# A change to a kernel

A Trainium2 kernel in raw Bass. Each change is traced through the code before it is run; then its result is given, and at the end why.

## The inputs

From the reference program:

~~~python
kernel_name = 'mk_xattn_ffn_d2_seqx_r8_c8e7ea'
~~~

The reference program's inputs, by name, type and shape:

~~~text
x: float32 [8, 128, 256]
ctx_2048: float32 [8, 128, 256]
L0_xattn_ssm_kernel: float32 [16, 256]
L0_xattn_D: float32 [16]
L0_ffn_Wr: float32 [256, 8]
L0_ffn_Wg: float32 [8, 256, 256]
L0_ffn_Wu: float32 [8, 256, 256]
L0_ffn_Wd: float32 [8, 256, 256]
L1_xattn_theta_w: float32 [64, 128]
L1_xattn_theta_b: float32 [64]
L1_xattn_phi_w: float32 [64, 128]
L1_xattn_phi_b: float32 [64]
L1_xattn_g_w: float32 [64, 128]
L1_xattn_g_b: float32 [64]
L1_xattn_ln_gamma: float32 [64, 256]
L1_xattn_ln_beta: float32 [64, 256]
L1_xattn_out_w: float32 [128, 64]
L1_xattn_out_b: float32 [128]
L1_ffn_gate_w: float32 [32, 256]
L1_ffn_w11: float32 [32, 128, 256]
L1_ffn_w33: float32 [32, 128, 256]
L1_ffn_w22: float32 [32, 256, 128]
L1_ffn_sw1: float32 [256, 256]
L1_ffn_sw2: float32 [256, 256]
L1_ffn_sw3: float32 [256, 256]
~~~

## The kernel

This version passes the check below. Parts that the changes do not touch are left out, as marked.

~~~python
from contextlib import ExitStack
import concourse.bass as bass
from concourse import mybir
P = 128
B, S, D = 8, 128, 256
TOK = B * S
KB = D // P
HALF = TOK // 2
HEADS, HD = 16, 8
PAIRS = HD * HD
KPAD = P - 1 + D + 1
UP_W = 2 * D
LAT = 64
E0, UNITS0 = 8, 16
E1, UNITS1 = 32, 34
GROUPS, GSIZE, TOPG, TOPK1 = 8, 4, 4, 6
ROUTE_SCALE = 2.5
SWIGLU_LIMIT = 7.0
EPS = 1e-5
CHUNK, TILES = 256, 2
TOPK = (2, TOPK1)
EXPERTS = (E0, E1)
UPE = (2, 1)
MAXC = tuple(-(-(TOK * k // CHUNK + e) * u // 4) * 4 // u for k, e, u in zip(TOPK, EXPERTS, UPE))
BASEC = (0, MAXC[0])
ROW = D + 4
NOWHERE = 1 << 24
LOWEST = -3.0e38
TAKEN = 9.0
PAD = -5.0
def build(nc, x_d, ctx_d, ctxr_d, filt_d, skip_d, wr_d, up0_d, down0_d, theta_d, theta_b_d, phi_d, phi_b_d, g_d, g_b_d,
          gamma_d, beta_d, outw_d, outb_d, gate_d, up1_d, down1_d, out_d, filt_s, rows_s, y0_s, y1_s):
    f32, f32r, i32 = mybir.dt.float32, mybir.dt.float32r, mybir.dt.int32
    ACT = mybir.ActivationFunctionType
    ALU = mybir.AluOpType
    AX = mybir.AxisListType
    def view(t, offset, dims):
        base = t[:]
        return bass.AP(base.tensor, base.offset + offset, [list(base.ap[0])] + [list(d) for d in dims])
    with ExitStack() as stack:
        def sb(name, shape, dt=f32):
            return stack.enter_context(nc.sbuf_tensor(name, shape, dt))
        def sem(name):
            return stack.enter_context(nc.semaphore(name))
# ... lines 45 to 47 left out
        ident = sb("ident", [P, P])
# ... lines 49 to 62 left out
        down_raw = [sb(f"down_raw{i}", [P, D]) for i in range(4)]
        w_hi = [sb(f"w_hi{i}", [P, UP_W], f32r) for i in range(2)]
        w_lo = [sb(f"w_lo{i}", [P, UP_W], f32r) for i in range(2)]
# ... lines 66 to 92 left out
        before = sb("before", [P, P])
# ... lines 94 to 104 left out
        empty = sb("empty", [P, ROW])
# ... lines 106 to 132 left out
        def scoped(name, shape, dt=f32):
            return scope.enter_context(nc.sbuf_tensor(name, shape, dt))
# ... lines 135 to 146 left out
        scope.close()
        silu_g = [scoped(f"silu_g{i}", [P, HALF]) for i in range(2)]
        hid = [scoped(f"hid{i}", [P, HALF]) for i in range(2)]
        clip = [scoped(f"clip{i}", [P, TILES * P]) for i in range(2)]
        hidT = [scoped(f"hidT{i}", [P, TILES * P]) for i in range(2)]
        rowbuf = [scoped(f"rowbuf{i}", [P, TILES, ROW]) for i in range(4)]
        meta = [scoped(f"meta{i}", [P, TILES, 2]) for i in range(4)]
        held = [scoped(f"held{i}", [P, TILES], i32) for i in range(4)]
        place = [scoped(f"place{i}", [P, TILES], i32) for i in range(4)]
        xT_hi = [scoped(f"xT_hi{i}", [P, TILES, KB, P], f32r) for i in range(2)]
        xT_lo = [scoped(f"xT_lo{i}", [P, TILES, KB, P], f32r) for i in range(2)]
        y_sb = [scoped(f"y_sb{i}", [P, TILES, D]) for i in range(4)]
        bank = [stack.enter_context(nc.psum_tensor(f"bank{i}", [P, 512], f32)) for i in range(8)]
        x_in, filt_in, skip_in, ctx_in, par_in, rw_in = (sem(n) for n in (
# ... lines 161 to 175 left out
        rows_init, init_made, ids_made = sem("rows_init"), sem("init_made"), sem("ids_made")
# ... lines 177 to 181 left out
        class Ffn:
            def __init__(self, n):
                self.up_in = [sem(f"up_in{n}_{i}") for i in range(4)]
                self.down_in = [sem(f"down_in{n}_{i}") for i in range(4)]
                self.rows_in = [sem(f"rows_in{n}_{i}") for i in range(4)]
                self.sent = [sem(f"sent{n}_{i}") for i in range(4)]
                for name in ("w_hi_made", "w_split", "xT_turned", "x_hi_made", "x_split", "up_done", "silu_made",
                             "clipped", "hid_made", "hidT_turned", "hidT_copied", "down_done", "y_made", "ticked"):
                    self.__dict__[name] = sem(f"{name}{n}")
        ffns = [Ffn(0), Ffn(1)]
        th_done, th_copied, ph_done, ph_copied, gx_done, gx_copied = (sem(n) for n in (
            "th_done", "th_copied", "ph_done", "ph_copied", "gx_done", "gx_copied"))
# ... lines 194 to 203 left out
        MAXT = [MAXC[n] * UPE[n] // 4 for n in range(2)]
        MINT = [EXPERTS[n] * UPE[n] // 4 for n in range(2)]
        def step_slot(i, r, ahead):
            return (r + ahead) % 4, i + (r + ahead) // 4
        def chunk_of(n, i, r, ahead):
            t = r + ahead
            if UPE[n] == 1:
                return 4 * i + t, True, True, t % 4, i + t // 4
            return 2 * i + t // 2, t % 2 == 0, t % 2 == 1, (t // 2) % 2, i + t // 4
        def run_steps(eng, n, step, more):
            peeled = UPE[n]
            for i in range(peeled):
                for r in range(4):
                    step(i, r, i == 0, False)
            with eng.Fori(peeled, more + (MINT[n] - 1)) as i:
                for r in range(4):
                    step(i, r, False, False)
            for r in range(4):
                step(more + (MINT[n] - 1), r, False, True)
        def is_zero(count):
            return isinstance(count, int) and count == 0
        def load_turns(eng, n):
            eng.wait_ge(table_made, n + 1)
            more = eng.value_load(more_i[n][0:1, 0:1], min_val=0, max_val=MAXT[n] - MINT[n])
            return more + MINT[n], more
        X_ATT0, X_FFN0, X_ATT1, X_END = 4, 8, 12, 20
        @block.sync
        def _(sp):
# ... lines 232 to 238 left out
            def load_toeplitz(h, slot):
                src = bass.AP(filt_s.tensor, filt_s.offset + h * KPAD, [[1, P], [1, D]])
                sp.dma_start(toep[slot][:], src).then_inc(toep_in[slot], 16)
            load_toeplitz(0, 0)
            load_toeplitz(1, 1)
            sp.dma_start(ctx_sb[:], ctx_d.rearrange("b s d -> s b d")).then_inc(ctx_in, 16)
            INIT = (MAXC[0] + MAXC[1]) // (HEADS // 2)
            assert INIT * (HEADS // 2) == MAXC[0] + MAXC[1]
            rows_v = rows_s.rearrange("(c t p) w -> p (c t) w", t=TILES, p=P)
            def empty_rows(i):
                sp.dma_start(rows_v[:, bass.ds(i * INIT * TILES, INIT * TILES)],
                             empty[:].unsqueeze(1).to_broadcast([P, INIT * TILES, ROW])).then_inc(rows_init, 16)
            sp.wait_ge(init_made, 1)
            empty_rows(0)
            with sp.Fori(1, HEADS // 2) as i:
                for slot in range(2):
                    sp.wait_ge(conv_done, 2 * i + slot - 1)
                    load_toeplitz(2 * i + slot, slot)
                empty_rows(i)
            for n in range(2):
                f, upe = ffns[n], UPE[n]
                if n == 1:
                    for u in range(2):
                        sp.dma_start(up_raw[u][:], up1_d[E1 + u]).then_inc(s_up_in, 16)
                        sp.dma_start(down_raw[u][:], down1_d[E1 + u]).then_inc(s_up_in, 16)
                turns, more = load_turns(sp, n)
                sp.wait_ge(rows_sent, 16 * B * (TOPK[0] + n * TOPK[1]))
                if n == 1:
                    sp.wait_ge(s_w_split, 2)
                    sp.wait_ge(s_down, 4)
                rows = rows_s.rearrange("(c t p) w -> c p t w", t=TILES, p=P)
                def unit(i, r, ahead):
                    c = chunk_of(n, i, r, ahead)[0]
                    e = sp.value_load(expert_i[n][0:1, bass.ds(c, 1)], min_val=0, max_val=EXPERTS[n] - 1)
                    return e * upe + (r + ahead) % upe
                def up_of(i, r, ahead):
                    return up_d[n][bass.ds(unit(i, r, ahead), 1)].squeeze(0)
                def down_of(i, r):
                    return down_d[n][bass.ds(unit(i, r, 0), 1)].squeeze(0)
                def rows_of(i, r, ahead):
                    return rows[bass.ds(BASEC[n] + chunk_of(n, i, r, ahead)[0], 1)].squeeze(0)
                def load(dst, src, done):
                    sp.dma_start(dst[:], src).then_inc(done, 16)
                for r in range(2):
                    if r < 2 // upe:
                        load(rowbuf[r], rows_of(0, r * upe, 0), f.rows_in[r])
                    load(up_raw[r], up_of(0, r, 0), f.up_in[r])
                def step(i, r, first, last):
                    s = 4 * i + r
                    down_src = down_of(i, r)
                    if not (last and r >= 2):
                        c, first_unit, _, cslot, _ = chunk_of(n, i, r, 2)
                        slot, _ = step_slot(i, r, 2)
                        up_src, rows_src = up_of(i, r, 2), rows_of(i, r, 2)
                        if not first:
                            sp.wait_ge(f.w_split, s - 1)
                            sp.wait_ge(f.x_split, c - (3 if upe == 1 else 1))
                        elif r >= 2:
                            sp.wait_ge(f.w_split, r - 1)
                            if upe == 1:
                                sp.wait_ge(f.x_split, r - 1)
                            else:
                                sp.wait_ge(f.x_split, 1)
                        if first_unit:
                            load(rowbuf[cslot], rows_src, f.rows_in[cslot])
                        load(up_raw[slot], up_src, f.up_in[slot])
                    if not first:
                        sp.wait_ge(f.down_done, s - 3)
                    load(down_raw[r], down_src, f.down_in[r])
# ... lines 308 to 322 left out
        def _(pool):
# ... lines 324 to 331 left out
            def products(h, slot):
                for blk in range(KB):
                    rows = ctxr_sb[:, blk].rearrange("p b (h j) -> p b h j", j=HD)[:, :, bass.ds(h, 1), :]\
                        .rearrange("p b o j -> p b (o j)")
                    k = rows.unsqueeze(3).to_broadcast([P, B, HD, HD])
                    v = rows.unsqueeze(2).to_broadcast([P, B, HD, HD])
                    last = nc.gpsimd.tensor_tensor(
                        kv[slot][:, blk].rearrange("p (b i j) -> p b i j", i=HD, j=HD), k, v, ALU.mult)
                last.then_inc(kv_made, 1)
            products(0, 0)
            products(1, 1)
            with pool.Fori(1, HEADS // 2) as i:
                for slot in range(2):
                    pool.wait_ge(conv_done, 2 * i + slot - 1)
                    products(2 * i + slot, slot)
            nc.gpsimd.memset(ones[:], 1.0).then_inc(ids_made, 1)
            nc.gpsimd.memset(upto[:], 1.0).then_inc(ids_made, 1)
            pool.wait_ge(ids_made, 3)
            nc.gpsimd.affine_select(out=before[:], in_=ones[:], compare_op=ALU.is_gt, fill=0.0, base=0,
                                    pattern=[[1, P]], channel_multiplier=-1)
# ... lines 352 to 358 left out
            nc.gpsimd.memset(avg[:], 1.0 / LAT).then_inc(consts_made, 1)
            for n in range(2):
                f = ffns[n]
                pool.wait_ge(rows_init, 16 * (HEADS // 2))
                for k in range(TOPK[n]):
                    pool.wait_ge(slots_made, n * TOPK[0] + k + 1)
                    for b in range(B):
                        if k == 0:
                            pool.wait_ge(h_staged, n * B + b + 1)
                        nc.gpsimd.indirect_dma_start(
                            out=rows_s, out_offset=bass.IndirectOffsetOnAxis(ap=slot_i[:, k, b:b + 1], axis=0),
                            in_=staged[:, b, k, :], in_offset=None).then_inc(rows_sent, 16)
                turns, more = load_turns(pool, n)
                def send(i, r, ahead):
                    c, _, last_unit, slot, _ = chunk_of(n, i, r, ahead)
                    if not last_unit:
                        return
                    if not is_zero(c):
                        pool.wait_ge(f.ticked, c)
                    pool.wait_ge(f.y_made, c + 1)
                    nc.gpsimd.tensor_tensor(tick[:], ident[0:1, 0:1], ident[0:1, 0:1], ALU.mult).then_inc(f.ticked, 1)
                    for t in range(TILES):
                        nc.gpsimd.indirect_dma_start(
                            out=y_s[n], out_offset=bass.IndirectOffsetOnAxis(ap=place[slot][:, t:t + 1], axis=0),
                            in_=y_sb[slot][:, t, :], in_offset=None, bounds_check=TOPK[n] * TOK - 1,
                            oob_is_err=False).then_inc(f.sent[slot], 16)
                def step(i, r, first, last):
                    if not (first and r < 3):
                        send(i, r, -3)
                run_steps(pool, n, step, more)
                for r in range(3):
                    send(turns, r, -3)
                if n == 0:
                    pool.wait_ge(normed, 3 * B)
                    pool.wait_ge(ctx_in, 16)
                    nc.gpsimd.tensor_tensor(x_sb[:], x_sb[:], ctx_sb[:], ALU.add).then_inc(ctx_added, 1)
                    for c in range(4):
                        pool.wait_ge(zg_made, c + 1)
                        chunk = tx[:, 2 * c:2 * c + 2]
                        nc.gpsimd.tensor_tensor(chunk, chunk, beta_sb[:].unsqueeze(1).to_broadcast([LAT, 2, D]),
                                                ALU.add).then_inc(zb_made, 1)
        @block.scalar
        def _(act):
# ... lines 402 to 409 left out
            def sqrt_of_var(k):
                act.wait_ge(var_ready, k + 1)
                nc.scalar.activation(std[:], veps[:], ACT.Sqrt).then_inc(std_ready, 1)
            sqrt_of_var(0)
            act.wait_ge(rw_in, 32)
            for n, w in enumerate((wr_sb, gate_sb)):
                nc.scalar.activation(rw[n][:, :, 0:EXPERTS[n]], w[:], ACT.Copy).then_inc(rw_hi_made, 1)
            for c in range(4):
                act.wait_ge(q_turned, c + 1)
# ... lines 419 to 423 left out
            for n in range(2):
# ... lines 425 to 445 left out
                if n == 1:
                    act.wait_ge(s_up_in, 64)
                    for u in range(2):
                        nc.scalar.activation(w_hi[u][:], up_raw[u][:], ACT.Copy).then_inc(s_w_hi, 1)
                    for q in range(4):
                        act.wait_ge(s_g_done, q + 1)
                        nc.scalar.activation(silu_g[q % 2][:], bank[4][:], ACT.Silu).then_inc(s_silu, 1)
                    for c in range(4):
                        act.wait_ge(s_down, 4)
# ... lines 455 to 458 left out
                def high_parts(i, r, ahead):
                    c, first_unit, _, cslot, _ = chunk_of(n, i, r, ahead)
                    if first_unit:
                        act.wait_ge(f.xT_turned, c + 1)
                        par = cslot % 2
                        nc.scalar.activation(xT_hi[par][:].rearrange("p t k c -> p (t k c)"), bank[2][:], ACT.Copy)\
                            .then_inc(f.x_hi_made, 1)
                    slot, filled = step_slot(i, r, ahead)
                    act.wait_ge(f.up_in[slot], 16 * filled + 16)
                    nc.scalar.activation(w_hi[slot % 2][:], up_raw[slot][:], ACT.Copy).then_inc(f.w_hi_made, 1)
                def copy_hidT(i, r, ahead):
                    s = 4 * i + r + ahead
                    act.wait_ge(f.hidT_turned, s + 1)
                    nc.scalar.activation(hidT[(r + ahead) % 2][:], bank[3][:, 0:TILES * P], ACT.Copy)\
                        .then_inc(f.hidT_copied, 1)
                high_parts(0, 0, 0)
                high_parts(0, 1, 0)
                def step(i, r, first, last):
                    s = 4 * i + r
                    act.wait_ge(f.up_done, s + 1)
                    gates_v = bank[r % 2][:].rearrange("p (t m c) -> p t m c", t=TILES, m=2)[:, :, 0, :]
                    nc.scalar.activation(silu_g[r % 2][:, 0:TILES * P].rearrange("p (t c) -> p t c", t=TILES),
                                         gates_v, ACT.Silu).then_inc(f.silu_made, 1)
                    if not (first and r == 0):
                        copy_hidT(i, r, -1)
                    if not (last and r >= 2):
                        high_parts(i, r, 2)
                run_steps(act, n, step, more)
                copy_hidT(turns, 0, -1)
                if n == 1:
                    continue
                act.wait_ge(par_in, 160)
# ... lines 491 to 499 left out
                def exps(b):
                    act.wait_ge(max_made, b + 1)
                    if b >= 2:
                        act.wait_ge(pT_turned, b - 1)
                    for t in range(KB):
                        last = nc.scalar.activation(prob[b % 2][:, t], bank[4 + b % 2][:, t * D:(t + 1) * D], ACT.Exp,
                                                    bias=nmax[:, b, t:t + 1], accum_out=psum_row[:, b, t:t + 1])
                    last.then_inc(exp_made, 1)
                def copy_pT(b):
                    act.wait_ge(pT_turned, b + 1)
                    if b >= 2:
                        act.wait_ge(tx_done, b - 1)
                    nc.scalar.activation(probT[b % 2][:].rearrange("p k t -> p (k t)"), bank[6 + b % 2][:], ACT.Copy)\
                        .then_inc(pT_copied, 1)
                def copy_tx(b):
                    act.wait_ge(tx_done, b + 1)
                    nc.scalar.activation(tx[:, b], bank[2 + b % 2][0:LAT, 0:D], ACT.Copy).then_inc(tx_copied, 1)
                exps(0)
                for b in range(B):
# ... lines 519 to 535 left out
        def _(dve):
            count = [0]
            def link(ins):
                count[0] += 1
                ins.then_inc(dve_step, 1)
                dve.wait_ge(dve_step, count[0])
            def newton(r, s, v, t):
                link(nc.vector.reciprocal(r, s))
                link(nc.vector.tensor_tensor(t, r, r, ALU.mult))
                link(nc.vector.tensor_tensor(t, t, v, ALU.mult))
                link(nc.vector.tensor_scalar(t, t, -0.5, 1.5, ALU.mult, ALU.add))
                link(nc.vector.tensor_tensor(r, r, t, ALU.mult))
# ... lines 548 to 560 left out
            def add_banks(turned, wait, first_bank):
                for c in range(4):
                    dve.wait_ge(turned, wait + c)
                    dst = x_sb[:, 2 * c:2 * c + 2].rearrange("p b d -> p (b d)")
                    ins = nc.vector.tensor_tensor(dst, dst, bank[first_bank + c][:], ALU.add)
                    ins.then_inc(x_added, 1)
# ... lines 567 to 601 left out
            for n in range(2):
# ... lines 603 to 754 left out
                def low_parts(i, r, ahead):
                    c, first_unit, _, cslot, _ = chunk_of(n, i, r, ahead)
                    if first_unit:
                        dve.wait_ge(f.x_hi_made, c + 1)
                        par = cslot % 2
                        nc.vector.tensor_copy(meta[cslot][:], rowbuf[cslot][:, :, D:D + 2])
                        nc.vector.tensor_tensor(xT_lo[par][:].rearrange("p t k c -> p (t k c)"), bank[2][:],
                                                xT_hi[par][:].rearrange("p t k c -> p (t k c)").bitcast(f32),
                                                ALU.subtract).then_inc(f.x_split, 1)
                    slot, _ = step_slot(i, r, ahead)
                    dve.wait_ge(f.w_hi_made, 4 * i + r + ahead + 1)
                    nc.vector.tensor_tensor(w_lo[slot % 2][:], up_raw[slot][:], w_hi[slot % 2][:].bitcast(f32),
                                            ALU.subtract).then_inc(f.w_split, 1)
                def take_y(i, r, ahead):
                    c, _, last_unit, slot, filled = chunk_of(n, i, r, ahead)
                    if not last_unit:
                        return
                    dve.wait_ge(f.down_done, 4 * i + r + ahead + 1)
                    if not is_zero(filled):
                        dve.wait_ge(f.sent[slot], 32 * filled)
                    nc.vector.tensor_copy(place[slot][:], held[slot][:])
                    nc.vector.tensor_copy(y_sb[slot][:].rearrange("p t d -> p (t d)"), bank[4 + slot % 2][:])\
                        .then_inc(f.y_made, 1)
                low_parts(0, 0, 0)
                low_parts(0, 1, 0)
                def step(i, r, first, last):
                    s = 4 * i + r
                    c, _, last_unit, cslot, _ = chunk_of(n, i, r, 0)
                    dve.wait_ge(f.silu_made, s + 1)
                    up_v = bank[r % 2][:].rearrange("p (t m c) -> p t m c", t=TILES, m=2)[:, :, 1, :]
                    sg = silu_g[r % 2][:, 0:TILES * P].rearrange("p (t c) -> p t c", t=TILES)
                    if n == 0:
                        nc.vector.tensor_scalar(clip[r % 2][:], silu_g[r % 2][:, 0:TILES * P], SWIGLU_LIMIT, None, ALU.min)\
                            .then_inc(f.clipped, 1)
                        dve.wait_ge(f.clipped, s + 1)
                        sg = clip[r % 2][:].rearrange("p (t c) -> p t c", t=TILES)
                    if last_unit:
                        if upe == 1 and not first:
                            dve.wait_ge(f.y_made, s - 3)
                        nc.vector.tensor_copy(held[cslot][:], meta[cslot][:, :, 1].bitcast(i32))
                    for t in range(TILES):
                        last_ins = nc.vector.scalar_tensor_tensor(
                            out=hid[r % 2][:, t * P:(t + 1) * P], in0=sg[:, t], scalar=meta[cslot][:, t, 0:1],
                            in1=up_v[:, t], op0=ALU.mult, op1=ALU.mult)
                    last_ins.then_inc(f.hid_made, 1)
                    if not (first and r < 3):
                        take_y(i, r, -3)
                    if not (last and r >= 2):
                        low_parts(i, r, 2)
                run_steps(dve, n, step, more)
                for r in range(3):
                    take_y(turns, r, -3)
                base_k = n * TOPK[0]
                for k in range(TOPK[n]):
                    dve.wait_ge(y_in_done[k % 2], 16 * (n * TOPK[0] // 2 + k // 2 + 1))
                    if k:
                        dve.wait_ge(y_in_used, base_k + k)
                    if k < TOPK[n] - 1:
                        ins = nc.vector.tensor_tensor(x_sb[:], x_sb[:], y_in[k % 2], ALU.add)
                        ins.then_inc(y_in_used, 1)
                    else:
                        for c in range(4):
# ... lines 817 to 831 left out
                def row_max(b):
                    dve.wait_ge(sc_done, b + 1)
                    nc.vector.tensor_reduce(nmax[:, b, :], bank[4 + b % 2][:].rearrange("p (k t) -> p k t", k=KB),
                                            AX.X, ALU.max, negate=True).then_inc(max_made, 1)
                def normalise(b):
                    dve.wait_ge(exp_made, b + 1)
                    link(nc.vector.reciprocal(prec[:, b, :], psum_row[:, b, :]))
                    for t in range(KB):
                        last = nc.vector.tensor_scalar(prob[b % 2][:, t], prob[b % 2][:, t], prec[:, b, t:t + 1],
                                                       None, ALU.mult)
                    last.then_inc(prob_made, 1)
                def tx_statistics(b):
                    dve.wait_ge(tx_copied, b + 1)
                    nc.vector.bn_stats(stats2[:, b, :], tx[:, b, :]).then_inc(tx_stats, 1)
# ... lines 846 to 881 left out
        def _(pe):
# ... lines 883 to 891 left out
            def convolve(h, slot, toep_wait, free):
                pe.wait_ge(kv_made, h + 1)
                pe.wait_ge(toep_in[slot], toep_wait)
                if free is not None:
                    pe.wait_ge(prod_made, free)
                y0, y1 = bank[4 + 2 * slot][:], bank[5 + 2 * slot][:]
                near, far = toep[slot][:, 0:P], toep[slot][:, P:2 * P]
                nc.tensor.matmul(y0, near, kv[slot][:, 0], start=True, stop=True)
                nc.tensor.matmul(y1, near, kv[slot][:, 1], start=True, stop=False)
                nc.tensor.matmul(y1, far, kv[slot][:, 0], start=False, stop=True).then_inc(conv_done, 1)
# ... lines 902 to 914 left out
            def three_passes(out, w, xs, start, stop):
                (wh, wl), (xh, xl) = w, xs
                nc.tensor.matmul(out, wh, xh, start=start, stop=False)
                nc.tensor.matmul(out, wh, xl, start=False, stop=False)
                return nc.tensor.matmul(out, wl, xh, start=False, stop=stop)
            for n in range(2):
# ... lines 921 to 945 left out
                def shared_up(q):
                    u, half = q // 2, q % 2
                    pe.wait_ge(s_w_split, u + 1)
                    if q:
                        pe.wait_ge(s_hid, q)
                    cols = slice(half * HALF, (half + 1) * HALF)
                    for m, done in enumerate((s_g_done, s_u_done)):
                        for k in range(KB):
                            wc = slice((m * KB + k) * P, (m * KB + k + 1) * P)
                            last = three_passes(bank[4 + m][:], (w_hi[u][:, wc], w_lo[u][:, wc]),
                                                (hT_hi[:, k, cols], hT_lo[:, k, cols]), k == 0, k == KB - 1)
                        last.then_inc(done, 1)
                def shared_down(q):
                    u, half = q // 2, q % 2
                    pe.wait_ge(s_hid, q + 1)
                    for k in range(KB):
                        last = nc.tensor.matmul(bank[2 * k + half][:], down_raw[u][:, k * P:(k + 1) * P],
                                                hid[q % 2][:], start=(u == 0), stop=(u == 1))
                    last.then_inc(s_down, 1)
# ... lines 965 to 986 left out
                def turn_rows(i, r, ahead):
                    c, first_unit, _, slot, filled = chunk_of(n, i, r, ahead)
                    if not first_unit:
                        return
                    pe.wait_ge(f.rows_in[slot], 16 * filled + 16)
                    for t in range(TILES):
                        for k in range(KB):
                            col = (t * KB + k) * P
                            last = nc.tensor.transpose(bank[2][:, col:col + P],
                                                       rowbuf[slot][:, t, k * P:(k + 1) * P], ident[:])
                    last.then_inc(f.xT_turned, 1)
                def up(i, r, first):
                    s = 4 * i + r
                    c, _, _, cslot, _ = chunk_of(n, i, r, 0)
                    pe.wait_ge(f.w_split, s + 1)
                    pe.wait_ge(f.x_split, c + 1)
                    if not (first and r < 2):
                        pe.wait_ge(f.hid_made, s - 1)
                    par = cslot % 2
                    for t in range(TILES):
                        for k in range(KB):
                            wh, wl = (w[r % 2][:].rearrange("p (m k c) -> p m k c", m=2, k=KB)[:, :, k, :]
                                      for w in (w_hi, w_lo))
                            xh, xl = xT_hi[par][:, t, k, :], xT_lo[par][:, t, k, :]
                            last = three_passes(bank[r % 2][:, t * 2 * P:(t + 1) * 2 * P], (xh, xl), (wh, wl),
                                                k == 0, k == KB - 1)
                    last.then_inc(f.up_done, 1)
                def turn_hid(i, r, ahead, first=False):
                    s = 4 * i + r + ahead
                    pe.wait_ge(f.hid_made, s + 1)
                    if not first:
                        pe.wait_ge(f.hidT_copied, s)
                    for t in range(TILES):
                        last = nc.tensor.transpose(bank[3][:, t * P:(t + 1) * P],
                                                   hid[(r + ahead) % 2][:, t * P:(t + 1) * P], ident[:])
                    last.then_inc(f.hidT_turned, 1)
                def down(i, r, ahead, first):
                    s = 4 * i + r + ahead
                    c, first_unit, last_unit, cslot, _ = chunk_of(n, i, r, ahead)
                    slot, filled = step_slot(i, r, ahead)
                    pe.wait_ge(f.hidT_copied, s + 1)
                    pe.wait_ge(f.down_in[slot], 16 * filled + 16)
                    if upe == 1 and not first:
                        pe.wait_ge(f.y_made, s - 1)
                    for t in range(TILES):
                        last = nc.tensor.matmul(bank[4 + cslot % 2][:, t * D:(t + 1) * D],
                                                hidT[(r + ahead) % 2][:, t * P:(t + 1) * P], down_raw[slot][:],
                                                start=first_unit and t == 0, stop=last_unit and t == TILES - 1,
                                                skip_group_check=True)
                    last.then_inc(f.down_done, 1)
                turn_rows(0, 0, 0)
                if upe == 1:
                    pe.wait_ge(f.x_split, 1)
                    turn_rows(0, 1, 0)
                def step(i, r, first, last):
                    up(i, r, first)
                    if not (first and r == 0):
                        turn_hid(i, r, -1, first and r == 1)
                    if not (last and r >= 2):
                        if chunk_of(n, i, r, 2)[1]:
                            pe.wait_ge(f.x_split, chunk_of(n, i, r, 2)[0])
                        turn_rows(i, r, 2)
                    if not (first and r < 2):
                        down(i, r, -2, first)
                run_steps(pe, n, step, more)
                turn_hid(turns, 0, -1)
                down(turns, 0, -2, False)
                down(turns, 1, -2, False)
                if n == 1:
                    continue
                pe.wait_ge(par_in, 160)
# ... lines 1058 to 1077 left out
                def scores(b):
                    if b >= 2:
                        pe.wait_ge(exp_made, b - 1)
                    for t in range(KB):
                        last = nc.tensor.matmul(bank[4 + b % 2][:, t * D:(t + 1) * D], thT[:, b, t * P:(t + 1) * P],
                                                phT[:, b, :], start=True, stop=True)
                    last.then_inc(sc_done, 1)
                def turn_probs(b):
                    pe.wait_ge(prob_made, b + 1)
                    if b >= 2:
                        pe.wait_ge(pT_copied, b - 1)
                    for k in range(KB):
                        for t in range(KB):
                            col = k * D + t * P
                            last = nc.tensor.transpose(bank[6 + b % 2][:, col:col + P],
                                                       prob[b % 2][:, t, k * P:(k + 1) * P], ident[:])
                    last.then_inc(pT_turned, 1)
                def weigh(b):
                    pe.wait_ge(pT_copied, b + 1)
                    if b == 0:
                        pe.wait_ge(gx_copied, 2)
                    if b >= 2:
                        pe.wait_ge(tx_copied, b - 1)
                    for k in range(KB):
                        last = nc.tensor.matmul(bank[2 + b % 2][0:LAT, 0:D], gx[:, b, k, :], probT[b % 2][:, k, :],
                                                start=(k == 0), stop=(k == KB - 1))
                    last.then_inc(tx_done, 1)
# ... lines 1105 to 1122 left out
def kernel(x, ctx_2048, L0_xattn_ssm_kernel, L0_xattn_D, L0_ffn_Wr, L0_ffn_Wg, L0_ffn_Wu, L0_ffn_Wd,
# ... lines 1124 to 1129 left out
    def arr(a):
        return np.ascontiguousarray(np.asarray(a))
    def by_hidden(w):
        return w.reshape(-1, KB, P, P).transpose(0, 2, 1, 3).reshape(-1, P, KB * P)
    def halves(w):
        return w.reshape(-1, D, KB, P).transpose(0, 2, 1, 3).reshape(-1, D, P)
# ... lines 1136 to 1159 left out
    ins = [nc.dram_tensor(f"in_{k}", a.shape, mybir.dt.from_np(a.dtype), kind="ExternalInput").ap()
           for k, a in arrays.items()]
    out = nc.dram_tensor("out", (B, S, D), f32, kind="ExternalOutput").ap()
    scratch = [nc.dram_tensor(name, shape, f32, kind="Internal").ap() for name, shape in (
# ... lines 1164 to 1169 left out
~~~

## The check

Each version is built for the chip and then run in the instruction-level simulator with its race detector on. The run must end, and the outputs must be finite and agree with the reference within bounds. A version can fail by a data race, a semaphore race, a deadlock, NaN or inf, wrong values, a read of memory that it has not written, or a refusal by the build. The simulator fills memory that was never written with NaN and refuses most reads of bytes that still belong to an earlier tile.

## Change 1, to the kernel above

~~~diff
--- before.py
+++ after.py
@@ -147,14 +147,11 @@
         scope.close()
         silu_g = [scoped(f"silu_g{i}", [P, HALF]) for i in range(2)]
         hid = [scoped(f"hid{i}", [P, HALF]) for i in range(2)]
-        clip = [scoped(f"clip{i}", [P, TILES * P]) for i in range(2)]
-        hidT = [scoped(f"hidT{i}", [P, TILES * P]) for i in range(2)]
         rowbuf = [scoped(f"rowbuf{i}", [P, TILES, ROW]) for i in range(4)]
         meta = [scoped(f"meta{i}", [P, TILES, 2]) for i in range(4)]
-        held = [scoped(f"held{i}", [P, TILES], i32) for i in range(4)]
         place = [scoped(f"place{i}", [P, TILES], i32) for i in range(4)]
-        xT_hi = [scoped(f"xT_hi{i}", [P, TILES, KB, P], f32r) for i in range(2)]
-        xT_lo = [scoped(f"xT_lo{i}", [P, TILES, KB, P], f32r) for i in range(2)]
+        xT_hi = [scoped(f"xT_hi{i}", [P, KB, TILES * P], f32r) for i in range(2)]
+        xT_lo = [scoped(f"xT_lo{i}", [P, KB, TILES * P], f32r) for i in range(2)]
         y_sb = [scoped(f"y_sb{i}", [P, TILES, D]) for i in range(4)]
         bank = [stack.enter_context(nc.psum_tensor(f"bank{i}", [P, 512], f32)) for i in range(8)]
         x_in, filt_in, skip_in, ctx_in, par_in, rw_in = (sem(n) for n in (
@@ -185,9 +182,11 @@
                 self.down_in = [sem(f"down_in{n}_{i}") for i in range(4)]
                 self.rows_in = [sem(f"rows_in{n}_{i}") for i in range(4)]
                 self.sent = [sem(f"sent{n}_{i}") for i in range(4)]
-                for name in ("w_hi_made", "w_split", "xT_turned", "x_hi_made", "x_split", "up_done", "silu_made",
-                             "clipped", "hid_made", "hidT_turned", "hidT_copied", "down_done", "y_made", "ticked"):
-                    self.__dict__[name] = sem(f"{name}{n}")
+                (self.w_hi_made, self.w_split, self.xT_turned, self.x_hi_made, self.x_split, self.up_done,
+                 self.silu_made, self.hid_made, self.down_done, self.y_made, self.ticked) = (
+                    sem(f"{name}{n}") for name in (
+                        "w_hi_made", "w_split", "xT_turned", "x_hi_made", "x_split", "up_done", "silu_made",
+                        "hid_made", "down_done", "y_made", "ticked"))
         ffns = [Ffn(0), Ffn(1)]
         th_done, th_copied, ph_done, ph_copied, gx_done, gx_copied = (sem(n) for n in (
             "th_done", "th_copied", "ph_done", "ph_copied", "gx_done", "gx_copied"))
@@ -242,25 +241,26 @@
             load_toeplitz(0, 0)
             load_toeplitz(1, 1)
             sp.dma_start(ctx_sb[:], ctx_d.rearrange("b s d -> s b d")).then_inc(ctx_in, 16)
-            INIT = (MAXC[0] + MAXC[1]) // (HEADS // 2)
-            assert INIT * (HEADS // 2) == MAXC[0] + MAXC[1]
             rows_v = rows_s.rearrange("(c t p) w -> p (c t) w", t=TILES, p=P)
-            def empty_rows(i):
-                sp.dma_start(rows_v[:, bass.ds(i * INIT * TILES, INIT * TILES)],
-                             empty[:].unsqueeze(1).to_broadcast([P, INIT * TILES, ROW])).then_inc(rows_init, 16)
+            def empty_rows(chunk, count):
+                sp.dma_start(rows_v[:, bass.ds(chunk * TILES, count * TILES)],
+                             empty[:].unsqueeze(1).to_broadcast([P, count * TILES, ROW])).then_inc(rows_init, 16)
+            INIT = MAXC[0] // (HEADS // 2)
             sp.wait_ge(init_made, 1)
-            empty_rows(0)
+            empty_rows(0, INIT)
             with sp.Fori(1, HEADS // 2) as i:
                 for slot in range(2):
                     sp.wait_ge(conv_done, 2 * i + slot - 1)
                     load_toeplitz(2 * i + slot, slot)
-                empty_rows(i)
+                empty_rows(i * INIT, INIT)
             for n in range(2):
                 f, upe = ffns[n], UPE[n]
                 if n == 1:
                     for u in range(2):
                         sp.dma_start(up_raw[u][:], up1_d[E1 + u]).then_inc(s_up_in, 16)
                         sp.dma_start(down_raw[u][:], down1_d[E1 + u]).then_inc(s_up_in, 16)
+                    for c in range(0, MAXC[1], 8):
+                        empty_rows(BASEC[1] + c, 8)
                 turns, more = load_turns(sp, n)
                 sp.wait_ge(rows_sent, 16 * B * (TOPK[0] + n * TOPK[1]))
                 if n == 1:
@@ -359,7 +359,7 @@
             nc.gpsimd.memset(avg[:], 1.0 / LAT).then_inc(consts_made, 1)
             for n in range(2):
                 f = ffns[n]
-                pool.wait_ge(rows_init, 16 * (HEADS // 2))
+                pool.wait_ge(rows_init, 16 * (HEADS // 2 + n * MAXC[1] // 8))
                 for k in range(TOPK[n]):
                     pool.wait_ge(slots_made, n * TOPK[0] + k + 1)
                     for b in range(B):
@@ -383,11 +383,10 @@
                             in_=y_sb[slot][:, t, :], in_offset=None, bounds_check=TOPK[n] * TOK - 1,
                             oob_is_err=False).then_inc(f.sent[slot], 16)
                 def step(i, r, first, last):
-                    if not (first and r < 3):
-                        send(i, r, -3)
+                    if not (first and r == 0):
+                        send(i, r, -1)
                 run_steps(pool, n, step, more)
-                for r in range(3):
-                    send(turns, r, -3)
+                send(turns, 0, -1)
                 if n == 0:
                     pool.wait_ge(normed, 3 * B)
                     pool.wait_ge(ctx_in, 16)
@@ -461,30 +460,33 @@
                     if first_unit:
                         act.wait_ge(f.xT_turned, c + 1)
                         par = cslot % 2
-                        nc.scalar.activation(xT_hi[par][:].rearrange("p t k c -> p (t k c)"), bank[2][:], ACT.Copy)\
+                        nc.scalar.activation(xT_hi[par][:].rearrange("p k c -> p (k c)"), bank[2 + par][:], ACT.Copy)\
                             .then_inc(f.x_hi_made, 1)
                     slot, filled = step_slot(i, r, ahead)
                     act.wait_ge(f.up_in[slot], 16 * filled + 16)
                     nc.scalar.activation(w_hi[slot % 2][:], up_raw[slot][:], ACT.Copy).then_inc(f.w_hi_made, 1)
-                def copy_hidT(i, r, ahead):
-                    s = 4 * i + r + ahead
-                    act.wait_ge(f.hidT_turned, s + 1)
-                    nc.scalar.activation(hidT[(r + ahead) % 2][:], bank[3][:, 0:TILES * P], ACT.Copy)\
-                        .then_inc(f.hidT_copied, 1)
+                def take_y(i, r, ahead):
+                    c, _, last_unit, slot, _ = chunk_of(n, i, r, ahead)
+                    if not last_unit:
+                        return
+                    act.wait_ge(f.down_done, 4 * i + r + ahead + 1)
+                    for t in range(TILES):
+                        last = nc.scalar.activation(y_sb[slot][:, t], bank[4 + slot % 2][:, t * D:(t + 1) * D],
+                                                    ACT.Copy, scale=meta[slot][:, t, 0:1])
+                    last.then_inc(f.y_made, 1)
                 high_parts(0, 0, 0)
                 high_parts(0, 1, 0)
                 def step(i, r, first, last):
                     s = 4 * i + r
                     act.wait_ge(f.up_done, s + 1)
-                    gates_v = bank[r % 2][:].rearrange("p (t m c) -> p t m c", t=TILES, m=2)[:, :, 0, :]
-                    nc.scalar.activation(silu_g[r % 2][:, 0:TILES * P].rearrange("p (t c) -> p t c", t=TILES),
-                                         gates_v, ACT.Silu).then_inc(f.silu_made, 1)
-                    if not (first and r == 0):
-                        copy_hidT(i, r, -1)
+                    nc.scalar.activation(silu_g[r % 2][:, 0:TILES * P], bank[r % 2][:, 0:TILES * P], ACT.Silu)\
+                        .then_inc(f.silu_made, 1)
                     if not (last and r >= 2):
                         high_parts(i, r, 2)
+                    if not (first and r == 0):
+                        take_y(i, r, -1)
                 run_steps(act, n, step, more)
-                copy_hidT(turns, 0, -1)
+                take_y(turns, 0, -1)
                 if n == 1:
                     continue
                 act.wait_ge(par_in, 160)
@@ -757,53 +759,37 @@
                     if first_unit:
                         dve.wait_ge(f.x_hi_made, c + 1)
                         par = cslot % 2
+                        if not (isinstance(c, int) and c < 4 // upe):
+                            dve.wait_ge(f.y_made, c - 4 // upe + 1)
                         nc.vector.tensor_copy(meta[cslot][:], rowbuf[cslot][:, :, D:D + 2])
-                        nc.vector.tensor_tensor(xT_lo[par][:].rearrange("p t k c -> p (t k c)"), bank[2][:],
-                                                xT_hi[par][:].rearrange("p t k c -> p (t k c)").bitcast(f32),
+                        nc.vector.tensor_tensor(xT_lo[par][:].rearrange("p k c -> p (k c)"), bank[2 + par][:],
+                                                xT_hi[par][:].rearrange("p k c -> p (k c)").bitcast(f32),
                                                 ALU.subtract).then_inc(f.x_split, 1)
                     slot, _ = step_slot(i, r, ahead)
                     dve.wait_ge(f.w_hi_made, 4 * i + r + ahead + 1)
                     nc.vector.tensor_tensor(w_lo[slot % 2][:], up_raw[slot][:], w_hi[slot % 2][:].bitcast(f32),
                                             ALU.subtract).then_inc(f.w_split, 1)
-                def take_y(i, r, ahead):
-                    c, _, last_unit, slot, filled = chunk_of(n, i, r, ahead)
-                    if not last_unit:
-                        return
-                    dve.wait_ge(f.down_done, 4 * i + r + ahead + 1)
-                    if not is_zero(filled):
-                        dve.wait_ge(f.sent[slot], 32 * filled)
-                    nc.vector.tensor_copy(place[slot][:], held[slot][:])
-                    nc.vector.tensor_copy(y_sb[slot][:].rearrange("p t d -> p (t d)"), bank[4 + slot % 2][:])\
-                        .then_inc(f.y_made, 1)
                 low_parts(0, 0, 0)
                 low_parts(0, 1, 0)
                 def step(i, r, first, last):
                     s = 4 * i + r
-                    c, _, last_unit, cslot, _ = chunk_of(n, i, r, 0)
+                    _, _, last_unit, cslot, filled = chunk_of(n, i, r, 0)
                     dve.wait_ge(f.silu_made, s + 1)
-                    up_v = bank[r % 2][:].rearrange("p (t m c) -> p t m c", t=TILES, m=2)[:, :, 1, :]
-                    sg = silu_g[r % 2][:, 0:TILES * P].rearrange("p (t c) -> p t c", t=TILES)
+                    if last_unit:
+                        if not is_zero(filled):
+                            dve.wait_ge(f.sent[cslot], 32 * filled)
+                        nc.vector.tensor_copy(place[cslot][:], meta[cslot][:, :, 1].bitcast(i32))
+                    up_v, sg = bank[r % 2][:, TILES * P:2 * TILES * P], silu_g[r % 2][:, 0:TILES * P]
+                    out = hid[r % 2][:, 0:TILES * P]
                     if n == 0:
-                        nc.vector.tensor_scalar(clip[r % 2][:], silu_g[r % 2][:, 0:TILES * P], SWIGLU_LIMIT, None, ALU.min)\
-                            .then_inc(f.clipped, 1)
-                        dve.wait_ge(f.clipped, s + 1)
-                        sg = clip[r % 2][:].rearrange("p (t c) -> p t c", t=TILES)
-                    if last_unit:
-                        if upe == 1 and not first:
-                            dve.wait_ge(f.y_made, s - 3)
-                        nc.vector.tensor_copy(held[cslot][:], meta[cslot][:, :, 1].bitcast(i32))
-                    for t in range(TILES):
-                        last_ins = nc.vector.scalar_tensor_tensor(
-                            out=hid[r % 2][:, t * P:(t + 1) * P], in0=sg[:, t], scalar=meta[cslot][:, t, 0:1],
-                            in1=up_v[:, t], op0=ALU.mult, op1=ALU.mult)
-                    last_ins.then_inc(f.hid_made, 1)
-                    if not (first and r < 3):
-                        take_y(i, r, -3)
+                        ins = nc.vector.scalar_tensor_tensor(out=out, in0=sg, scalar=SWIGLU_LIMIT, in1=up_v,
+                                                             op0=ALU.min, op1=ALU.mult)
+                    else:
+                        ins = nc.vector.tensor_tensor(out, sg, up_v, ALU.mult)
+                    ins.then_inc(f.hid_made, 1)
                     if not (last and r >= 2):
                         low_parts(i, r, 2)
                 run_steps(dve, n, step, more)
-                for r in range(3):
-                    take_y(turns, r, -3)
                 base_k = n * TOPK[0]
                 for k in range(TOPK[n]):
                     dve.wait_ge(y_in_done[k % 2], 16 * (n * TOPK[0] // 2 + k // 2 + 1))
@@ -991,8 +977,8 @@
                     pe.wait_ge(f.rows_in[slot], 16 * filled + 16)
                     for t in range(TILES):
                         for k in range(KB):
-                            col = (t * KB + k) * P
-                            last = nc.tensor.transpose(bank[2][:, col:col + P],
+                            col = (k * TILES + t) * P
+                            last = nc.tensor.transpose(bank[2 + slot % 2][:, col:col + P],
                                                        rowbuf[slot][:, t, k * P:(k + 1) * P], ident[:])
                     last.then_inc(f.xT_turned, 1)
                 def up(i, r, first):
@@ -1003,55 +989,41 @@
                     if not (first and r < 2):
                         pe.wait_ge(f.hid_made, s - 1)
                     par = cslot % 2
-                    for t in range(TILES):
+                    for m in range(2):
                         for k in range(KB):
-                            wh, wl = (w[r % 2][:].rearrange("p (m k c) -> p m k c", m=2, k=KB)[:, :, k, :]
-                                      for w in (w_hi, w_lo))
-                            xh, xl = xT_hi[par][:, t, k, :], xT_lo[par][:, t, k, :]
-                            last = three_passes(bank[r % 2][:, t * 2 * P:(t + 1) * 2 * P], (xh, xl), (wh, wl),
-                                                k == 0, k == KB - 1)
+                            wc = slice((m * KB + k) * P, (m * KB + k + 1) * P)
+                            last = three_passes(bank[r % 2][:, m * TILES * P:(m + 1) * TILES * P],
+                                                (w_hi[r % 2][:, wc], w_lo[r % 2][:, wc]),
+                                                (xT_hi[par][:, k], xT_lo[par][:, k]), k == 0, k == KB - 1)
                     last.then_inc(f.up_done, 1)
-                def turn_hid(i, r, ahead, first=False):
-                    s = 4 * i + r + ahead
-                    pe.wait_ge(f.hid_made, s + 1)
-                    if not first:
-                        pe.wait_ge(f.hidT_copied, s)
-                    for t in range(TILES):
-                        last = nc.tensor.transpose(bank[3][:, t * P:(t + 1) * P],
-                                                   hid[(r + ahead) % 2][:, t * P:(t + 1) * P], ident[:])
-                    last.then_inc(f.hidT_turned, 1)
-                def down(i, r, ahead, first):
+                def down(i, r, ahead):
                     s = 4 * i + r + ahead
                     c, first_unit, last_unit, cslot, _ = chunk_of(n, i, r, ahead)
                     slot, filled = step_slot(i, r, ahead)
-                    pe.wait_ge(f.hidT_copied, s + 1)
+                    pe.wait_ge(f.hid_made, s + 1)
                     pe.wait_ge(f.down_in[slot], 16 * filled + 16)
-                    if upe == 1 and not first:
-                        pe.wait_ge(f.y_made, s - 1)
+                    if first_unit and not (isinstance(c, int) and c < 2):
+                        pe.wait_ge(f.y_made, c - 1)
                     for t in range(TILES):
                         last = nc.tensor.matmul(bank[4 + cslot % 2][:, t * D:(t + 1) * D],
-                                                hidT[(r + ahead) % 2][:, t * P:(t + 1) * P], down_raw[slot][:],
+                                                hid[slot % 2][:, t * P:(t + 1) * P], down_raw[slot][:],
                                                 start=first_unit and t == 0, stop=last_unit and t == TILES - 1,
                                                 skip_group_check=True)
                     last.then_inc(f.down_done, 1)
                 turn_rows(0, 0, 0)
                 if upe == 1:
-                    pe.wait_ge(f.x_split, 1)
                     turn_rows(0, 1, 0)
                 def step(i, r, first, last):
                     up(i, r, first)
+                    if not (last and r >= 2):
+                        c, first_unit, _, _, _ = chunk_of(n, i, r, 2)
+                        if first_unit and not (isinstance(c, int) and c < 2):
+                            pe.wait_ge(f.x_split, c - 1)
+                        turn_rows(i, r, 2)
                     if not (first and r == 0):
-                        turn_hid(i, r, -1, first and r == 1)
-                    if not (last and r >= 2):
-                        if chunk_of(n, i, r, 2)[1]:
-                            pe.wait_ge(f.x_split, chunk_of(n, i, r, 2)[0])
-                        turn_rows(i, r, 2)
-                    if not (first and r < 2):
-                        down(i, r, -2, first)
+                        down(i, r, -1)
                 run_steps(pe, n, step, more)
-                turn_hid(turns, 0, -1)
-                down(turns, 0, -2, False)
-                down(turns, 1, -2, False)
+                down(turns, 0, -1)
                 if n == 1:
                     continue
                 pe.wait_ge(par_in, 160)
~~~

### Trace

1. The hunks, in order.
 - Buffers: `clip`, `hidT` and `held` go. `xT_hi`/`xT_lo` become [P, KB, 256], the same 512 words.
 - `Ffn`: `clipped`, `hidT_turned` and `hidT_copied` go, and 11 names are assigned.
 - SP: the initialisation of `rows_s` is split between the conv phase and the start of n=1.
 - Pool: the `rows_init` target changes, and `send` moves from -3 to -1.
 - ACT: it copies from `bank[2 + par]`, does a plain Silu, and gets `take_y` with `scale=meta`.
 - DVE: a `y_made` wait before `meta`, an earlier `place`, one op for `hid`, and no `take_y`.
 - PE: xT is k-major in banks 2/3, weights are stationary in `up`, `down` reads `hid` directly at -1, and `turn_hid` goes.

2. Names. The tuple on the left has w_hi_made, w_split, xT_turned, x_hi_made, x_split, up_done, silu_made, hid_made, down_done, y_made, ticked: 11, matching the 11 strings. Every printed use of a removed buffer or semaphore is removed too.

3. Row initialisation. MAXC[0]: 8+8=16 chunks, times 2 over 4 gives 8, times 4 over 2 gives 16. MAXC[1]: 24+32=56. INIT = 16//8 = 2, and trips 0..7 cover chunks 0..15. For n=1, `range(0, 56, 8)` gives 7 DMAs of 8 chunks from 16 to 71. Pool waits for 16*8=128, then 16*(8+7)=240, which matches. Could the n=1 DMAs race with the n=0 scatters into `rows_s`? SP has passed `sp.wait_ge(rows_sent, 16*B*2)` in n=0 first, and those scatters follow Pool's wait for 128. So neither the bytes nor the semaphore are contested. The n=1 scatters follow the wait for 240. `empty` comes from `sb`, on the long-lived stack, so its bytes are not reused.

4. The arithmetic of `up`. `turn_rows` puts block (t,k) at column (k*2+t)*128, so `xT_hi[par][:, k]` is [d, 256 tokens]. `three_passes(out, w, xs)` takes w as stationary [d, 128 hidden], `wc` at (m*KB+k)*P as the former (m k c) view had it. The output is [hidden, tokens], 256 columns for m=0 and 256 for m=1, one bank of 512. The start at m=1 clears the bank's bits; m=0 is already finished and its data stays. ACT reads columns 0:256 and DVE 256:512, gate and up as before.

5. `hid` and `down`. For n=0, `min(silu, 7) * up` is the former clip and product. The gate was a per-token factor on `hid`; it is now applied to tokens on the partitions of y, through `scale=meta[slot][:, t, 0:1]`. It commutes with the linear down projection, and both units of an n=0 chunk share it. `hid[:, t*P:(t+1)*P]` is [hidden, tokens], the right lhsT for `down_raw` [hidden, D]. The activation's scale is an SBUF [128,1] fp32 operand, which the Trainium skill's ScalarE page allows; bias stays the default. The fused DVE op has one SBUF and one PSUM tensor, hence one PSUM input.

6. Negative offsets. chunk_of(n, i, 0, -1): for n=0, c=2i-1, slot 1, last_unit True, first_unit False. For n=1, c=4i-1, slot 3. `step_slot` gives (r-1)%4, so `hid[slot % 2]` is the buffer of s-1. The tail calls at `turns` handle the last unit, and no unit is handled twice.

7. Can `hid[s%2]` be overwritten while `down(s-2)` reads it? DVE waits for `silu_made` s+1, ACT for `up_done` s+1, and `up(s)` stands in PE's queue after `down(s-2)`, issued in step s-1. The TensorE page states that matmuls complete in program order. This orders the accesses. `silu_g[s%2]` is rewritten after `up(s)`, which waited for `hid_made` s-1.

8. Banks 2/3. Chunk c uses bank 2+c%2. Before turning chunk c, PE waits for `x_split >= c-1`, so chunk c-2 has been read by ACT and then DVE. For n=1, step 1 turns chunk 3 after x_split >= 2; step 2 turns chunk 4 after 3. For n=0, chunk 2i+1 at r=0 waits for 2i. `xT_hi[par]` is rewritten only after `up_done` s+1: chunk 3 after up(1), and in n=0 chunk 2i+1 after up(4i-1).

9. The first write to bank 3 for the chunks of n=1 is now `turn_rows(0, 1, 0)`, with its former `x_split` wait gone. `shared_down` wrote bank 3 (k=1, half=1). Could a reader still be there? SP issues `rowbuf[1]` only after `s_down` 4, all n=1 `rows_sent` and `table_made`, but the reader of bank 3 and PE's waits lie in left-out lines. Bank 2, from the same set, was already written at this place by `turn_rows(0, 0, 0)`. Nothing printed shows bank 3 read later than that, so this stays a residual risk.

10. Banks 4/5. `down` of the first unit of c>=2 waits for `y_made >= c-1`, so ACT has read chunk c-2 in that bank. The start flag at t=0 clears the bits once; t=1 overwrites clear bits, and unit 1 of n=0 accumulates. ACT reads after `down_done` of the last unit. The first `down` now comes one step earlier, still behind `hid_made` 1, hence behind all preceding DVE reads.

11. `meta`. ACT now reads it in `take_y`. DVE rewrites slot c%2 (n=0) after y_made >= c-1 and slot c%4 (n=1) after y_made >= c-3: exactly the previous occupant. DVE's own read for `place` follows `silu_made`, which follows `x_split`, so it has a semaphore path from the write.

12. `place` and `y_sb`. DVE waits for `sent[cslot] >= 32*filled` before `place`; filled=i counts the earlier chunks in that slot for both n. ACT has no `sent` wait of its own. Is `y_sb` unprotected? Its `down_done` follows `hid_made`, which DVE issues after that `sent` wait. The path closes it. Pool reads both after `y_made` c+1, which follows the same chain.

13. Deadlock, n=0, step 4i. DVE's `low_parts` for chunk 2i+1 needs y_made 2i, that is take_y(4i-1) on ACT. ACT does silu(4i), then `high_parts`, needing PE's turn of chunk 2i+1, then `take_y`. PE does up, turn (x_split 2i, already there), then down(4i-1), needing hid_made 4i from DVE's previous step. There is no cycle. SP's down load for s needs down_done s-3 and w_split s-1, both earlier. For n=1, step 2, chunk 4 needs y_made 1, which ACT gave in step 1. The last trip skips the ahead parts on all engines alike.

14. Overlay addresses. Removing `clip`, `hidT` and `held` shifts later scoped buffers down over other phases' bytes. The first FFN loads follow `rows_sent`, and the later phases follow y through `sent`. Lines 135 to 146 are left out, so the exact overlaps cannot be formed; total space does not grow.

15. Weighing. No printed line gives a fault. The riskiest new access is ACT's `take_y` reading `meta` and writing `y_sb`; it is closed by `dve.wait_ge(f.y_made, c - 4 // upe + 1)` and by `dve.wait_ge(f.sent[cslot], 32 * filled)` ahead of `hid_made`. The early write of bank 3 in n=1 is the main doubt, and a race there would be the likeliest failure. The forecast is a pass.

Verdict before the run: it passes the check (chance of passing: 83 in 100).

### Result

The version passed the check.

## Why change 1 passed

A near version failed with a data race:

~~~text
RaceCondition: Single-core race (core 0)
READ(meta0) without proper synchronization with prior op WRITE(meta0) which is DVE instruction #529, but this READ is only synchronized with DVE instructions through #528.
Prior Instruction I-3311 : DVE TensorCopy wait:S[x_hi_made1]>=1 out=[dt.float32@meta0_set:[[4, 128], [1, 4]]] in=[dt.float32@rowbuf0_set+256:[[520, 128], [260, 2], [1, 2]]] 
Current Instruction I-3320 : DVE TensorCopy out=[dt.int32@place0_set:[[2, 128], [1, 2]]] in=[dt.int32@meta0_set+1:[[4, 128], [2, 2]]] 
~~~

From that version to this one:

~~~diff
--- before.py
+++ after.py
@@ -775,9 +775,9 @@
                     s = 4 * i + r
                     _, _, last_unit, cslot, filled = chunk_of(n, i, r, 0)
+                    dve.wait_ge(f.silu_made, s + 1)
                     if last_unit:
                         if not is_zero(filled):
                             dve.wait_ge(f.sent[cslot], 32 * filled)
                         nc.vector.tensor_copy(place[cslot][:], meta[cslot][:, :, 1].bitcast(i32))
-                    dve.wait_ge(f.silu_made, s + 1)
                     up_v, sg = bank[r % 2][:, TILES * P:2 * TILES * P], silu_g[r % 2][:, 0:TILES * P]
                     out = hid[r % 2][:, 0:TILES * P]
~~~

The easiest place to break is n=1, step 0. With `UPE` 1, unit 0 is already a last unit, so DVE reads `meta[0]` into `place[0]` soon after its own write of `meta[0]` in `low_parts(0, 0, 0)`. That write carries no increment; the following `xT_lo` subtract raises `x_split`.

`dve.wait_ge(f.silu_made, s + 1)` ahead of the copy closes it. PE's `up` waits for `x_split` 1, ACT's Silu waits for `up_done` 1, and DVE then waits for `silu_made` 1.

The near version puts that wait after the copy. With `filled` zero there is no `sent` wait, and the waits on `x_hi_made` and `w_hi_made` report ACT's work, not DVE's write. The message shows this pair: the write is #529 with `S[x_hi_made1]>=1`, and the read into `place0` is ordered only through #528. In n=0 the first copy comes at r=1, after step 0's wait for `silu_made` 1, which covers chunk 0.

The rule, that a DVE read of a DVE write needs proper synchronization (a wait or an explicit drain), is drawn from the message. The Trainium skill's VectorE page agrees, though it reports that one intervening DVE op removes the measured staleness.

The trace in hindsight. Step 11 decided it: "DVE's own read for `place` follows `silu_made`, which follows `x_split`". The near version breaks exactly that path. Step 15 ranked ACT's `take_y` as riskier, with valid closing lines.



Steps 9 and 14 rested on left-out lines: earlier readers of bank 3, and the overlay addresses. The result settles both for the checker, as it does the deadlock trace of step 13; nothing is settled for the chip (not run).

To carry over. When a DVE copy of a value that DVE itself wrote is moved or added, follow a semaphore path from that write to the read on the first trip, separately for each unit count, since the wait that covers it may sit only a line above.
